# Scatter edge pass: three small working arrays moved out of SBUF into spare PSUM columns

A Trainium2 kernel in raw Bass, reviewed for correctness before it was run.

## The reference

~~~python
import numpy as np
import jax
import jax.numpy as jnp
def _softmax(x, axis=-1):
    return jax.nn.softmax(x, axis=axis)
def _gelu(x):
    return jax.nn.gelu(x, approximate=True)
def _silu(x):
    return jax.nn.silu(x)
def _sigmoid(x):
    return jax.nn.sigmoid(x)
def _layernorm(x, axis=-1, eps=1e-05):
    m = jnp.mean(x, axis=axis, keepdims=True)
    v = jnp.var(x, axis=axis, keepdims=True)
    return (x - m) / jnp.sqrt(v + eps)
def _scatter_add(tgt, idx, src, axis=0):
    return tgt.at[idx].add(src)
def _segment_sum(src, seg, n):
    return jax.ops.segment_sum(src, seg, n)
kernel_name = 'mk_gnn_preln_d4_gnn_r8_3448a7'
def setup_inputs(seed: int=0):
    np.random.seed(seed)
    _w = jnp.asarray
    def _rec_inputs():
        import jax
        import jax.numpy as jnp
        _gk = jax.random.key(seed)
        x = 0.4998 + 0.2887 * jax.random.normal(jax.random.fold_in(_gk, 1), (12500, 16), jnp.float32)
        _s = jax.random.randint(jax.random.fold_in(_gk, 2), (200000,), 0, 12500, jnp.int32)
        _d = jax.random.randint(jax.random.fold_in(_gk, 3), (200000,), 0, 12500, jnp.int32)
        _loop = jnp.arange(12500, dtype=jnp.int32)
        src = jnp.concatenate([_s, _d, _loop])
        dst = jnp.concatenate([_d, _s, _loop])
        _o = jnp.argsort(dst, stable=True)
        src = src[_o]
        dst = dst[_o]
        edge_attr_16 = -0.00010739 + 0.99994 * jax.random.normal(jax.random.fold_in(_gk, 12), (412500, 16), jnp.float32)
        edge_attr_6 = jax.random.uniform(jax.random.fold_in(_gk, 13), (412500, 6), jnp.float32, 0.0, 1)
        edge_attr_8 = -5.3897e-05 + 0.999841 * jax.random.normal(jax.random.fold_in(_gk, 14), (412500, 8), jnp.float32)
        edge_type_90 = jax.random.randint(jax.random.fold_in(_gk, 16), (412500,), 0, 90, jnp.int32)
        edge_weight = jax.random.uniform(jax.random.fold_in(_gk, 17), (412500,), jnp.float32, 0.0, 1)
        node_vec1 = -0.00472126 + 0.997171 * jax.random.normal(jax.random.fold_in(_gk, 18), (12500, 1), jnp.float32)
        return (x, src, dst, edge_attr_16, edge_attr_6, edge_attr_8, edge_type_90, edge_weight, node_vec1)
    x, src, dst, edge_attr_16, edge_attr_6, edge_attr_8, edge_type_90, edge_weight, node_vec1 = _rec_inputs()
    def _L0_gnn_setup():
        import jax, jax.numpy as jnp
        import numpy as np
        N_NODES = 12500
        key = jax.random.key(seed)
        k1, k2, k3, k4 = jax.random.split(key, 4)
        E = 400000
        D = 16
        x = jax.random.uniform(k1, (N_NODES, D), dtype=jnp.float32)
        edge_index = jax.random.randint(k2, (2, E), 0, N_NODES, dtype=jnp.int64)
        edge_probs = jax.random.uniform(k3, (E,), dtype=jnp.float32)
        weight = jnp.ones((D,), dtype=jnp.float32)
        self_loop_weight = jnp.asarray(0.1, dtype=jnp.float32)
        return {'x': x, 'edge_index': edge_index, 'edge_probs': edge_probs, 'weight': weight, 'self_loop_weight': self_loop_weight}
    _L0_gnn_all = _L0_gnn_setup()
    _L0_gnn_in = {k: v for k, v in _L0_gnn_all.items() if k in ('weight', 'self_loop_weight')}
    del _L0_gnn_all
    def _L1_gnn_setup():
        import jax, jax.numpy as jnp
        import numpy as np
        N_NODES = 12500
        N_EDGES = 400000
        D_NODE = 16
        D_EDGE = 8
        D_HIDDEN = 16
        key = jax.random.key(seed)
        ks = jax.random.split(key, 8)
        node_features = jax.random.normal(ks[0], (N_NODES, D_NODE), dtype=jnp.float32)
        edge_attr_e3nn = jax.random.normal(ks[1], (N_EDGES, D_EDGE), dtype=jnp.float32)
        node_attr_scalar_raw = jax.random.normal(ks[2], (N_NODES, 1), dtype=jnp.float32)
        W_msg_tp = jax.random.normal(ks[3], (D_NODE, D_EDGE, D_HIDDEN), dtype=jnp.float32)
        W_msg_lin = jax.random.normal(ks[4], (D_HIDDEN, D_HIDDEN), dtype=jnp.float32)
        W_upd_tp = jax.random.normal(ks[5], (D_NODE, D_HIDDEN, D_HIDDEN), dtype=jnp.float32)
        W_upd_lin = jax.random.normal(ks[6], (D_HIDDEN, D_NODE), dtype=jnp.float32)
        edge_index = jax.random.randint(ks[7], (2, N_EDGES), 0, N_NODES, dtype=jnp.int64)
        return {'node_features': node_features, 'edge_attr_e3nn': edge_attr_e3nn, 'node_attr_scalar_raw': node_attr_scalar_raw, 'W_msg_tp': W_msg_tp, 'W_msg_lin': W_msg_lin, 'W_upd_tp': W_upd_tp, 'W_upd_lin': W_upd_lin, 'edge_index': edge_index}
    _L1_gnn_all = _L1_gnn_setup()
    _L1_gnn_in = {k: v for k, v in _L1_gnn_all.items() if k in ('W_msg_tp', 'W_msg_lin', 'W_upd_tp', 'W_upd_lin')}
    del _L1_gnn_all
    def _L2_gnn_setup():
        import jax, jax.numpy as jnp
        import numpy as np
        N, E, IN, OUT, R, B = (6250, 100000, 16, 16, 90, 30)
        key = jax.random.key(seed)
        ks = jax.random.split(key, 9)
        h = jax.random.normal(ks[0], (N, IN), dtype=jnp.float32)
        he = jax.random.normal(ks[1], (E, IN), dtype=jnp.float32)
        Ws = jax.random.normal(ks[2], (OUT, IN), dtype=jnp.float32) * 0.1
        Wa = jax.random.normal(ks[3], (1, 3 * OUT), dtype=jnp.float32) * 0.1
        weight = jax.random.normal(ks[4], (B, IN, OUT), dtype=jnp.float32) * 0.1
        w_comp = jax.random.normal(ks[5], (R, B), dtype=jnp.float32) * 0.1
        src = jax.random.randint(ks[6], (E,), 0, N)
        dst = jax.random.randint(ks[7], (E,), 0, N)
        rel_type = jax.random.randint(ks[8], (E,), 0, R)
        return {'h': h, 'he': he, 'Ws': Ws, 'Wa': Wa, 'weight': weight, 'w_comp': w_comp, 'src': src, 'dst': dst, 'rel_type': rel_type}
    _L2_gnn_all = _L2_gnn_setup()
    _L2_gnn_in = {k: v for k, v in _L2_gnn_all.items() if k in ('Ws', 'Wa', 'weight', 'w_comp')}
    del _L2_gnn_all
    def _L3_gnn_setup():
        import jax, jax.numpy as jnp
        import numpy as np
        LATENT = 16
        KDIM = 128
        EDIM = 6
        DEPTH = 4
        N_NODES = 6250
        N_EDGES = 100000
        def _kernel_net(edge_attr, kW1, kb1, kW2, kb2, kW3, kb3):
            h = jax.nn.gelu(edge_attr @ kW1 + kb1)
            h = jax.nn.gelu(h @ kW2 + kb2)
            return h @ kW3 + kb3
        key = jax.random.key(seed)
        ks = jax.random.split(key, 12)
        inp = {'nodes': jax.random.normal(ks[0], (N_NODES, LATENT), dtype=jnp.float32), 'edge_index': jax.random.randint(ks[1], (2, N_EDGES), 0, N_NODES, dtype=jnp.int64), 'edge_attr': jax.random.uniform(ks[2], (N_EDGES, EDIM), dtype=jnp.float32), 'kW1': jax.random.normal(ks[3], (EDIM, KDIM), dtype=jnp.float32) / np.sqrt(EDIM), 'kb1': jnp.zeros((KDIM,), dtype=jnp.float32), 'kW2': jax.random.normal(ks[4], (KDIM, KDIM), dtype=jnp.float32) / np.sqrt(KDIM), 'kb2': jnp.zeros((KDIM,), dtype=jnp.float32), 'kW3': jax.random.normal(ks[5], (KDIM, LATENT * LATENT), dtype=jnp.float32) / np.sqrt(KDIM), 'kb3': jnp.zeros((LATENT * LATENT,), dtype=jnp.float32), 'root_W': jax.random.normal(ks[6], (DEPTH, LATENT, LATENT), dtype=jnp.float32) / np.sqrt(LATENT), 'root_b': jnp.zeros((DEPTH, LATENT), dtype=jnp.float32)}
        return inp
    _L3_gnn_all = _L3_gnn_setup()
    _L3_gnn_in = {k: v for k, v in _L3_gnn_all.items() if k in ('kW1', 'kb1', 'kW2', 'kb2', 'kW3', 'kb3', 'root_W', 'root_b')}
    del _L3_gnn_all
    return {'x': x, 'src': src, 'dst': dst, 'edge_attr_16': edge_attr_16, 'edge_attr_6': edge_attr_6, 'edge_attr_8': edge_attr_8, 'edge_type_90': edge_type_90, 'edge_weight': edge_weight, 'node_vec1': node_vec1, 'L0_gnn_weight': _L0_gnn_in['weight'], 'L0_gnn_self_loop_weight': _L0_gnn_in['self_loop_weight'], 'L1_gnn_W_msg_tp': _L1_gnn_in['W_msg_tp'], 'L1_gnn_W_msg_lin': _L1_gnn_in['W_msg_lin'], 'L1_gnn_W_upd_tp': _L1_gnn_in['W_upd_tp'], 'L1_gnn_W_upd_lin': _L1_gnn_in['W_upd_lin'], 'L2_gnn_Ws': _L2_gnn_in['Ws'], 'L2_gnn_Wa': _L2_gnn_in['Wa'], 'L2_gnn_weight': _L2_gnn_in['weight'], 'L2_gnn_w_comp': _L2_gnn_in['w_comp'], 'L3_gnn_kW1': _L3_gnn_in['kW1'], 'L3_gnn_kb1': _L3_gnn_in['kb1'], 'L3_gnn_kW2': _L3_gnn_in['kW2'], 'L3_gnn_kb2': _L3_gnn_in['kb2'], 'L3_gnn_kW3': _L3_gnn_in['kW3'], 'L3_gnn_kb3': _L3_gnn_in['kb3'], 'L3_gnn_root_W': _L3_gnn_in['root_W'], 'L3_gnn_root_b': _L3_gnn_in['root_b']}
def reference(x, src, dst, edge_attr_16, edge_attr_6, edge_attr_8, edge_type_90, edge_weight, node_vec1, L0_gnn_weight, L0_gnn_self_loop_weight, L1_gnn_W_msg_tp, L1_gnn_W_msg_lin, L1_gnn_W_upd_tp, L1_gnn_W_upd_lin, L2_gnn_Ws, L2_gnn_Wa, L2_gnn_weight, L2_gnn_w_comp, L3_gnn_kW1, L3_gnn_kb1, L3_gnn_kW2, L3_gnn_kb2, L3_gnn_kW3, L3_gnn_kb3, L3_gnn_root_W, L3_gnn_root_b):
    import jax
    import jax.numpy as jnp
    def _L0_gnn_ref(x, edge_index, edge_probs, weight, self_loop_weight):
        import jax, jax.numpy as jnp
        import numpy as np
        N_NODES = 12500
        src = edge_index[0]
        dst = edge_index[1]
        messages = x[src] * edge_probs[:, None] * weight
        out = jax.ops.segment_sum(messages, dst, num_segments=N_NODES)
        out = out + x * self_loop_weight
        return jnp.clip(x + out, 0.0, 1.0)
    def _L1_gnn_ref(node_features, edge_attr_e3nn, node_attr_scalar_raw, W_msg_tp, W_msg_lin, W_upd_tp, W_upd_lin, edge_index):
        import jax, jax.numpy as jnp
        import numpy as np
        N_NODES = 12500
        N_EDGES = 400000
        D_NODE = 16
        D_EDGE = 8
        D_HIDDEN = 16
        n_nodes = node_features.shape[0]
        row = edge_index[0]
        col = edge_index[1]
        norm_msg_tp = 1.0 / np.float32(np.sqrt(D_NODE * D_EDGE))
        norm_upd_tp = 1.0 / np.float32(np.sqrt(D_NODE * D_HIDDEN))
        norm_lin = 1.0 / np.float32(np.sqrt(D_HIDDEN))
        x_j = node_features[col]
        m = jnp.einsum('ei,ej,ijh->eh', x_j, edge_attr_e3nn, W_msg_tp) * norm_msg_tp
        m = jax.nn.silu(m)
        m = m @ W_msg_lin * norm_lin
        agg = jax.ops.segment_sum(m, row, num_segments=n_nodes)
        u = jnp.einsum('ni,nh,ihk->nk', node_features, agg, W_upd_tp) * norm_upd_tp
        u = jax.nn.silu(u)
        u = u @ W_upd_lin * norm_lin
        return node_features + u
    def _L2_gnn_ref(h, he, Ws, Wa, weight, w_comp, src, dst, rel_type):
        import jax, jax.numpy as jnp
        import numpy as np
        N, E, IN, OUT, R, B = (6250, 100000, 16, 16, 90, 30)
        n_nodes, in_dim = h.shape
        num_bases, _, out_dim = weight.shape
        num_rels = w_comp.shape[0]
        V = weight.reshape(in_dim, num_bases, out_dim)
        W_rel = jnp.matmul(w_comp, V).reshape(num_rels, in_dim, out_dim)
        h_src = h[src]
        z_src = h_src @ Ws.T
        z_dst = h[dst] @ Ws.T
        z_e = he @ Ws.T
        e = jnp.concatenate([z_src, z_e, z_dst], axis=1) @ Wa.T
        msg = jnp.einsum('ei,eio->eo', h_src, W_rel[rel_type]) * e
        h_out = jax.ops.segment_sum(msg, dst, num_segments=n_nodes)
        return h_out
    def _L3_gnn_ref(nodes, edge_attr, kW1, kb1, kW2, kb2, kW3, kb3, root_W, root_b, edge_index):
        import jax, jax.numpy as jnp
        import numpy as np
        LATENT = 16
        KDIM = 128
        EDIM = 6
        DEPTH = 4
        N_NODES = 6250
        N_EDGES = 100000
        def _kernel_net(edge_attr, kW1, kb1, kW2, kb2, kW3, kb3):
            h = jax.nn.gelu(edge_attr @ kW1 + kb1)
            h = jax.nn.gelu(h @ kW2 + kb2)
            return h @ kW3 + kb3
        src, dst = (edge_index[0], edge_index[1])
        n = nodes.shape[0]
        w = _kernel_net(edge_attr, kW1, kb1, kW2, kb2, kW3, kb3).reshape(-1, LATENT, LATENT)
        deg = jax.ops.segment_sum(jnp.ones((src.shape[0],), nodes.dtype), dst, num_segments=n)
        inv_deg = jnp.where(deg > 0, 1.0 / jnp.maximum(deg, 1.0), 0.0)[:, None]
        for i in range(DEPTH):
            msg = jnp.einsum('ei,eio->eo', nodes[src], w)
            agg = jax.ops.segment_sum(msg, dst, num_segments=n)
            agg = agg * inv_deg
            nodes = jax.nn.gelu(agg + nodes @ root_W[i] + root_b[i])
        return nodes
    edge_index = jnp.stack([src, dst])
    h = jnp.maximum(_layernorm(x, axis=-1), 0.0)
    x = x + _L0_gnn_ref(h, edge_index, edge_weight, L0_gnn_weight, L0_gnn_self_loop_weight)
    h = jnp.maximum(_layernorm(x, axis=-1), 0.0)
    x = x + _L1_gnn_ref(h, edge_attr_8, node_vec1, L1_gnn_W_msg_tp, L1_gnn_W_msg_lin, L1_gnn_W_upd_tp, L1_gnn_W_upd_lin, edge_index)
    h = jnp.maximum(_layernorm(x, axis=-1), 0.0)
    x = x + _L2_gnn_ref(h, edge_attr_16, L2_gnn_Ws, L2_gnn_Wa, L2_gnn_weight, L2_gnn_w_comp, src, dst, edge_type_90)
    h = jnp.maximum(_layernorm(x, axis=-1), 0.0)
    x = x + _L3_gnn_ref(h, edge_attr_6, L3_gnn_kW1, L3_gnn_kb1, L3_gnn_kW2, L3_gnn_kb2, L3_gnn_kW3, L3_gnn_kb3, L3_gnn_root_W, L3_gnn_root_b, edge_index)
    return x
_drawn_inputs = setup_inputs
def setup_inputs(seed=0):
    import zlib
    import numpy as np
    out = dict(_drawn_inputs(seed))
    spreads = {'L0_gnn_weight': (1.0, 0.2),
     'L3_gnn_kb1': (0.0, 0.1),
     'L3_gnn_kb2': (0.0, 0.1),
     'L3_gnn_kb3': (0.0, 0.1),
     'L3_gnn_root_b': (0.0, 0.1)}
    factors = {}
    for name, (base, spread) in spreads.items():
        noise = np.random.default_rng([zlib.crc32(name.encode()), seed]).standard_normal(out[name].shape)
        drawn = base * np.exp(spread * noise) if base else spread * noise
        out[name] = jnp.asarray(drawn.astype(out[name].dtype))
    for name, factor in factors.items():
        out[name] = (out[name] * factor).astype(out[name].dtype)
    return out
~~~

## The kernel before

This version passed the check below.

Parts that the change does not touch are left out, as marked.

~~~python
from contextlib import ExitStack, contextmanager
import numpy as np
import concourse.bass as bass
from concourse import mybir
F32 = mybir.dt.float32
I32 = mybir.dt.int32
BF16 = mybir.dt.bfloat16
F16 = mybir.dt.float16
F8 = mybir.dt.float8e4
ALU = mybir.AluOpType
ACT = mybir.ActivationFunctionType
AX = mybir.AxisListType.X
P = 128
N = 12500
E = 412500
D = 16
NQ = -(-N // P)
NP_ = P * NQ
C = 12
G = 4
GROUPS = C // G
HALVES = 2
RING = 4
T = -(-E // (P * C * HALVES)) * C * HALVES
EP = P * T
TURNS = T // (C * HALVES)
DD = D * D
CHUNKS = T // C
CE = C * P
CW = C + 1
TURN_GROUPS = HALVES * GROUPS
GE = G * P
RELS = 90
BASES = 30
KDIM = 128
EDIM = 6
EDGE8 = 8
DEPTH = 4
LN_EPS = 1e-5
OWNERS = P // D
RANGE = NP_ // OWNERS
BANK = 4
RCOLS = RANGE // BANK
KT = -(-RANGE // P)
PIECES = 3
LAST = RANGE - (KT - 1) * P
NEAR = KT // 2
SHARES = tuple(tuple(range(g * KT // GROUPS, (g + 1) * KT // GROUPS)) for g in range(GROUPS))
PLACE_SHIFT = 2.0 ** -12
HOT_SLOPE = 2.0 ** 22
HOT_IS = 2.0 ** -5
ADDED = 8
HOT = C - ADDED
BLOCKS = -(-NQ // 8)
# ... lines 55 to 64 left out
def phase(nc, *names):
    sems = [nc.alloc_semaphore(unique(nc, n)) for n in names]
# ... lines 67 to 76 left out
def build(nc, a, out):
    with ExitStack() as ctx:
        def sb(name, shape, dt=F32, where=ctx):
            return where.enter_context(nc.sbuf_tensor(unique(nc, name), shape, dt))
        def ps(name, shape, where, dt=F32):
            return where.enter_context(nc.psum_tensor(unique(nc, name), shape, dt))
        def dram(name, shape, dt=F32):
            return nc.dram_tensor(name, shape, dt).ap()
# ... lines 85 to 144 left out
        SB = dict(locals())
# ... lines 146 to 179 left out
def constants(nc, a, SB):
# ... lines 181 to 209 left out
    with ExitStack() as ctx:
        ii = ctx.enter_context(nc.sbuf_tensor(unique(nc, "iota_i32"), [P, RANGE], I32))
        with phase(nc, "zeroed", "loaded", "iota_made", "dve_step") as (block, zeroed, loaded, iota_made, dve_step):
            @block.gpsimd
            def _(pool):
                pool.iota(ii[:, :], pattern=[[1, RANGE]], base=0, channel_multiplier=0).then_inc(iota_made, 1)
                pool.wait_ge(dve_step, 3)
                pool.iota(ii[:, 0:1], pattern=[[0, 1]], base=0, channel_multiplier=1).then_inc(iota_made, 1)
# ... lines 218 to 228 left out
            def _(dve):
# ... lines 230 to 245 left out
                c.step(dve.tensor_scalar(g("upper")[:, :], g("iota_row")[:, :], g("iota_col")[:, 0:1], None, ALU.is_gt))
def split_index(dve, c, key, base, whole, rest, t_i, t_f):
    c.step(dve.tensor_scalar(t_f, key, 1.0 / base, None, ALU.mult))
    c.step(dve.tensor_copy(t_i, t_f))
# ... lines 250 to 257 left out
def destinations(nc, a, SB):
    contw, joins = SB["contw"], SB["joins"]
    with ExitStack() as ctx:
        cont = ctx.enter_context(nc.sbuf_tensor(unique(nc, "cont"), [P, T], F32))
        ti = ctx.enter_context(nc.sbuf_tensor(unique(nc, "ends_i32"), [P, T], I32))
        tmp = ctx.enter_context(nc.sbuf_tensor(unique(nc, "ends_tmp"), [P, T], F32))
        tf = ctx.enter_context(nc.sbuf_tensor(unique(nc, "ends_f32"), [P, T], F32))
        small = ctx.enter_context(nc.sbuf_tensor(unique(nc, "ends_small"), [P, 8], F32))
        diag = ctx.enter_context(nc.sbuf_tensor(unique(nc, "first_diag"), [P, P], F32))
        ones = ctx.enter_context(nc.sbuf_tensor(unique(nc, "first_ones"), [P, P], F32))
        later = ctx.enter_context(nc.sbuf_tensor(unique(nc, "later"), [P, P], F32))
        total = ctx.enter_context(nc.psum_tensor(unique(nc, "falls_total"), [P, 1], F32))
        first_row = ctx.enter_context(nc.psum_tensor(unique(nc, "first_row"), [P, P], F32))
# ... lines 271 to 316 left out
def source_places(nc, a, SB):
    with ExitStack() as ctx:
        ti = ctx.enter_context(nc.sbuf_tensor(unique(nc, "starts_i32"), [P, T], I32))
        tf = ctx.enter_context(nc.sbuf_tensor(unique(nc, "starts_f32"), [P, T], F32))
        tmp = ctx.enter_context(nc.sbuf_tensor(unique(nc, "starts_tmp"), [P, T], F32))
# ... lines 322 to 331 left out
def source_rows(nc, a, SB):
    with ExitStack() as ctx:
        def sb(name, shape, dt):
            return ctx.enter_context(nc.sbuf_tensor(unique(nc, name), shape, dt))
# ... lines 336 to 361 left out
def relation_weights(nc, a, SB):
    with ExitStack() as ctx:
        basis = ctx.enter_context(nc.sbuf_tensor(unique(nc, "basis"), [BASES, D, D], F32))
        comp = ctx.enter_context(nc.sbuf_tensor(unique(nc, "comp"), [BASES, RELS], F32))
        made = ctx.enter_context(nc.sbuf_tensor(unique(nc, "rel_made"), [RELS, D, D], F32))
        back = ctx.enter_context(nc.sbuf_tensor(unique(nc, "rel_back"), [RELS, D, D], F32))
        ws = ctx.enter_context(nc.sbuf_tensor(unique(nc, "ws"), [D, D], F32))
        wa = ctx.enter_context(nc.sbuf_tensor(unique(nc, "wa"), [D, 3], F32))
        war = ctx.enter_context(nc.sbuf_tensor(unique(nc, "wa_rep"), [D, 3, P], F32))
        p_rel = ctx.enter_context(nc.psum_tensor(unique(nc, "p_rel"), [RELS, DD], F32))
        wsr = ctx.enter_context(nc.sbuf_tensor(unique(nc, "ws_rep"), [D, OWNERS, D], F32))
        p_vec = ctx.enter_context(nc.psum_tensor(unique(nc, "p_vec"), [P, 3 * D], F32))
        p_col = ctx.enter_context(nc.psum_tensor(unique(nc, "p_col"), [P, 1], F32))
        with phase(nc, "loaded", "rep_made", "pe_done", "copied", "stored", "reloaded", "dve_step") as (
# ... lines 376 to 396 left out
            def _(dve):
                dve.wait_ge(loaded, 64)
                dve.tensor_copy(war[:, :, :], bcast(wa[:, :], 2, P)).then_inc(rep_made, 1)
                dve.tensor_copy(wsr[:, :, :], bcast(ws[:, :], 1, OWNERS)).then_inc(rep_made, 1)
                dve.wait_ge(pe_done, 1)
                dve.tensor_copy(made[:, :, :].rearrange("r i o -> r (i o)"), p_rel[:, :]).then_inc(copied, 1)
# ... lines 403 to 464 left out
def edge_pass(nc, a, SB, kind, table):
    W = 32 if kind == "relational" else 16
    F = 32 if kind == "relational" else 16
    X = {"weighted": 4, "relational": C // 4, "kernel_net": 0, "kernel_kept": 4}[kind]
    FW = D + 1 if kind == "relational" else D
    fold = SB["fold_rel"] if kind == "relational" else SB["fold"]
    XH = -(-X // 4)
    XC = X * P // max(XH, 1)
    J0 = C - X
    AHEAD = 1 if kind == "relational" else 2
    XE = X * P
    EARLY = RING - 1
# ... lines 477 to 481 left out
    with ExitStack() as ctx:
        def sb(name, shape, dt=F32):
            return ctx.enter_context(nc.sbuf_tensor(unique(nc, name), shape, dt))
        def ps(name, shape):
            return ctx.enter_context(nc.psum_tensor(unique(nc, name), shape, F32))
# ... lines 487 to 537 left out
        with phase(nc, *names) as (block, *sems):
            S = dict(zip(names, sems))
# ... lines 540 to 546 left out
            def _(sp):
                def load_whole():
                    for t in range(0, NEAR, 2):
                        sp.dma_start(whole[:, t, :].rearrange("r (o f) -> r o f", o=OWNERS), table_v[t * P:(t + 1) * P, :, :]).then_inc(S["near_in"], 16)
                    for t in range(NEAR, KT - 1, 2):
                        sp.dma_start(whole[:, t, :].rearrange("r (o f) -> r o f", o=OWNERS), table_v[t * P:(t + 1) * P, :, :]).then_inc(S["far_in"], 16)
                    sp.wait_ge(S["whole_clear"], 1)
                    for s in range(PIECES):
                        sp.dma_start(whole[s * LAST:(s + 1) * LAST, KT - 1, :].rearrange("r (o f) -> r o f", o=OWNERS),
                                     table_v[(KT - 1) * P:RANGE, :, :]).then_inc(S["far_in"], 16)
                def load(k, r, q, at):
                    i, b = q * (RING // HALVES) + r // HALVES, r % HALVES
# ... lines 559 to 567 left out
                    if kind == "kernel_kept":
                        for g in range(GROUPS):
                            if not first:
                                sp.wait_ge(w_used, k * 2 - (1 if g < GROUPS - 1 else 0))
                            sp.dma_start(w_in[:, b, g, :], SB["kept"][b][bass.ds(i * GROUPS + g, 1), :, :].rearrange("k p w -> (k p) w")).then_inc(w_landed[b * GROUPS + g], 16)
                    if X and (at is None or at + AHEAD < CHUNKS):
                        sp.wait_ge(S["places_hot"], k + AHEAD)
# ... lines 575 to 587 left out
                def load_places(k, b):
                    sp.dma_start(place_b[:, b, :], SB["place_row"][bass.ds(k * CE + J0 * P, XE)].partition_broadcast(P)).then_inc(place_in[b], 16)
                def load_ranges(k, b):
                    sp.dma_start(range_b[:, b, :], SB["range_row"][bass.ds(k * CE + J0 * P, XE)].partition_broadcast(P)).then_inc(range_in[b], 16)
                def store(k, b):
                    sp.wait_ge(out_made, k + 1)
# ... lines 594 to 733 left out
            def _(act):
# ... lines 735 to 795 left out
                def load_whole():
                    for t in range(1, NEAR, 2):
                        act.dma_start(whole[:, t, :].rearrange("r (o f) -> r o f", o=OWNERS), table_v[t * P:(t + 1) * P, :, :]).then_inc(S["near_in"], 16)
                    for t in range(NEAR + 1, KT - 1, 2):
                        act.dma_start(whole[:, t, :].rearrange("r (o f) -> r o f", o=OWNERS), table_v[t * P:(t + 1) * P, :, :]).then_inc(S["far_in"], 16)
                load_whole()
                if kind == "weighted":
# ... lines 803 to 818 left out
            def _(dve):
# ... lines 820 to 829 left out
                def hot_relations(k, i, b, at):
                    dve.wait_ge(attr_in[b], (i + 1) * 32)
                    if at is None or at >= HALVES:
                        dve.wait_ge(w_made, (k - 1) * GROUPS)
                    dve.tensor_scalar(onehot[:, b, :], types[:, b, :], SB["iota_col"][0:RELS, 0:1], None, ALU.is_equal).then_inc(S["hot_made"], 1)
                def hot_places(i, b, first):
                    k = i * HALVES + b
# ... lines 837 to 847 left out
                def pick(k, b, turn_no, first=False):
# ... lines 849 to 852 left out
                    dve.scalar_tensor_tensor(out=picked[:, :].rearrange("p (h e) -> p h e", h=XH),
                                             in0=range_b[:, b, :].rearrange("p (h e) -> p h e", h=XH), scalar=SB["range_col"][:, 0:1],
                                             in1=in_place[b], op0=ALU.is_equal, op1=ALU.mult).then_inc(S["picked_made"], 1)
                def fetch(k, b, r):
                    rows_x = got[:, r, J0 * W:C * W].rearrange("p (j f) -> p j f", f=W)
# ... lines 858 to 863 left out
                def scan(k, b, first):
# ... lines 865 to 867 left out
                    dve.tensor_tensor_scan(
                        run[:, b, :, :].rearrange("p f j -> p (f j)"), mask[:, b, :, :].rearrange("p f j -> p (f j)"),
                        msg[:, b, :, :].rearrange("p f j -> p (f j)"), 0.0, ALU.mult, ALU.add).then_inc(S["scanned"], 1)
                def idx_ahead(k, r, q, at):
                    if at is None or at + EARLY < CHUNKS:
# ... lines 873 to 1028 left out
def node_slots(nc, SB):
    deg, node_at, stat = SB["inv_deg"], SB["node_at"], SB["stat"]
    incl, has, t2 = stat[:, 0, :], stat[:, 1, :], stat[:, 2, :]
    with ExitStack() as ctx:
        ones = ctx.enter_context(nc.sbuf_tensor(unique(nc, "slot_ones"), [P, NQ], F32))
        spare = ctx.enter_context(nc.sbuf_tensor(unique(nc, "slot_spare"), [P, NQ], F32))
        off = ctx.enter_context(nc.psum_tensor(unique(nc, "slot_off"), [P, 1], F32))
# ... lines 1036 to 1059 left out
def collect(nc, SB, sums, F, depth=None):
    agg, h, tmp = SB["agg"], SB["h"], SB["tmp"]
    with ExitStack() as ctx:
        fixed = ctx.enter_context(nc.sbuf_tensor(unique(nc, "fixed"), [P, F], F32))
        hT = ctx.enter_context(nc.sbuf_tensor(unique(nc, "hT"), [P, 2, P], F32))
        carry = ctx.enter_context(nc.psum_tensor(unique(nc, "carry"), [P, 512], F32))[:, 0:F]
        pt = [ctx.enter_context(nc.psum_tensor(unique(nc, f"pt{k}"), [P, 512], F32))[:, 0:P] for k in range(2)]
        pz = [ctx.enter_context(nc.psum_tensor(unique(nc, f"pz{k}"), [P, 512], F32))[:, 0:P] for k in range(2)]
# ... lines 1068 to 1121 left out
def first_rows(nc, a, SB, table):
    with ExitStack() as ctx:
        head_at = ctx.enter_context(nc.sbuf_tensor(unique(nc, "head_at"), [P, C], I32))
# ... lines 1125 to 1140 left out
def rows_unsorted(nc, a, SB, table):
# ... lines 1142 to 1144 left out
    FOURS = T // G
    with ExitStack() as ctx:
        def sb(name, shape, dt=F32):
            return ctx.enter_context(nc.sbuf_tensor(unique(nc, name), shape, dt))
# ... lines 1149 to 1159 left out
        in_place = ctx.enter_context(nc.psum_tensor(unique(nc, "in_place"), [P, GE], F32))
        in_row = ctx.enter_context(nc.psum_tensor(unique(nc, "in_row"), [P, 512], F32))
        with phase(nc, "zeroed", "table_in", "key_in", "hot_made", "placed", "picked_made", "rows_made", "found_made", "stored", "dve_step") as (
# ... lines 1163 to 1168 left out
            def _(sp):
# ... lines 1170 to 1175 left out
                with when(sp, SB, True):
                    sp.wait_ge(zeroed, 1)
                    for t in range(KT):
                        w = min(P, RANGE - t * P)
                        sp.dma_start(whole[0:w, t, :].rearrange("r (o f) -> r o f", o=OWNERS), parts_v[t * P:t * P + w, :, :]).then_inc(table_in, 16)
                    fours(sp, turn)
                    sp.wait_ge(stored, FOURS * 16)
# ... lines 1183 to 1198 left out
            def _(dve):
                def turn(k, first):
# ... lines 1201 to 1204 left out
                    for t in range(KT):
                        ins = dve.tensor_scalar(hot[:, t, :], place[:, :], SB["lanes"][:, t:t + 1], None, ALU.is_equal)
                    ins.then_inc(hot_made, 1)
                    dve.wait_ge(placed, k + 1)
                    dve.scalar_tensor_tensor(out=picked[:, :], in0=own[:, :], scalar=SB["range_col"][:, 0:1],
                                             in1=in_place[:, :], op0=ALU.is_equal, op1=ALU.mult).then_inc(picked_made, 1)
                    dve.wait_ge(rows_made, k + 1)
                    if not first:
# ... lines 1213 to 1215 left out
                with when(dve, SB, True):
# ... lines 1217 to 1220 left out
                    for s in range(1, PIECES):
                        c.step(dve.tensor_tensor(whole[:, :, :], whole[:, :, :], parts[:, s - 1, :, :], ALU.subtract))
                        c.step(dve.tensor_copy(parts[:, s, :, :], whole[:, :, :]))
                    assert c.n == 2 * PIECES - 1, c.n
                    fours(dve, turn)
def edge_pass_scatter(nc, a, SB):
    SPLITS = 3
    clear_added(nc, SB)
    with ExitStack() as late:
        result = SB["rows"][:, 0:RANGE]
        ctx = late.enter_context(ExitStack())
        def sb(name, shape, dt=F32):
            return ctx.enter_context(nc.sbuf_tensor(unique(nc, name), shape, dt))
        contw = SB["contw"]
        starts_v = SB["starts"][0:EP, :].rearrange("(p t) f -> p (t f)", p=P)
        attr = sb("attr", [P, HALVES, CE])
        st = sb("st", [P, HALVES, C * D])
        stf = sb("stf", [P, HALVES, D, CW])
        mask = sb("mask", [P, HALVES, D, CW])
        rows_f = sb("rows_f", [P, HALVES, D, CW])
        rows_r = sb("rows_r", [P, HALVES, C, D, EDGE8])
        outer = SB["tmp"][:, 0:2 * GE].rearrange("p (n e) -> p n e", n=2)
        act_msg = sb("act_msg", [P, HALVES, C * D])
        owner = sb("owner", [P, OWNERS, HOT], BF16)
        spread = sb("spread", [P, HALVES, HOT, SPLITS, P], BF16)
        hot = sb("hot", [P, HALVES, HOT, RANGE], BF16)
        src_b = SB["rows"][:, :].bitcast(I32)[:, 0:HALVES * ADDED * P].rearrange("p (b e) -> p b e", b=HALVES)
        agg_b = SB["agg"][:, :].bitcast(BF16)
        same = agg_b[:, 0:HALVES * ADDED * P].rearrange("p (b y q) -> p b y q", b=HALVES, y=ADDED)
        before = agg_b[:, HALVES * ADDED * P:(HALVES + 1) * ADDED * P].rearrange("p (y q) -> p y q", y=ADDED)
        cuts = (HALVES + 1) * ADDED * P
        parts = agg_b[:, cuts:cuts + HALVES * SPLITS * C * D].rearrange("p (b s e) -> p b s e", b=HALVES, s=SPLITS)
        rest_at = (cuts + HALVES * SPLITS * C * D) // 2
        rest = SB["agg"][:, rest_at:rest_at + C * D]
        lower = sb("lower", [P, P], BF16)
        key = sb("key", [P, ADDED])
        again = sb("again", [P, ADDED])
        shift = sb("shift", [P, ADDED])
        add_idx = sb("add_idx", [P, HALVES, ADDED], I32)
        add_rows = SB["rows"][:, HALVES * ADDED * P:HALVES * ADDED * (P + D)].rearrange("p (b e) -> p b e", b=HALVES)
        names = ["attr_in0", "attr_in1", "st_in0", "st_in1", "src_in0", "src_in1", "turned", "mask_made", "filled", "repeated", "xrep_made", "outer_made",
                 "msg_made", "silu_made", "cut", "spread_made", "hot_made", "scattered", "same_made", "same_summed", "rows_made",
                 "dve_step", "turn_open", "lower_made", "tails"] + [f"added{y}" for y in range(ADDED)]
        with ExitStack() as pctx:
            acc = [pctx.enter_context(nc.psum_tensor(unique(nc, f"acc{k}"), [P, 512], F32)) for k in range(BANK)]
            xrep = [pctx.enter_context(nc.psum_tensor(unique(nc, f"xrep{k}"), [P, GE], F32)) for k in range(2)]
            msg = pctx.enter_context(nc.psum_tensor(unique(nc, "msg"), [P, 512], F32))
            summed = pctx.enter_context(nc.psum_tensor(unique(nc, "summed"), [P, 512], F32))
            summed_v = summed[:, 0:ADDED * SPLITS * D].rearrange("p (y s f) -> p y s f", s=SPLITS, f=D)
            parts_v = parts.rearrange("p b s (j f) -> p b s j f", f=D)
            with phase(nc, *names) as (block, *sems):
                S = dict(zip(names, sems))
                attr_in, st_in, src_in = ([S[f"{n}0"], S[f"{n}1"]] for n in ("attr_in", "st_in", "src_in"))
                added = [S[f"added{y}"] for y in range(ADDED)]
                src_flat = a["src_row"].rearrange("p t -> (p t)")
                def chunks(eng, body, first, last):
                    for k in range(first):
                        body(k, k % HALVES, k // HALVES, k)
# ... lines 1279 to 1284 left out
                def _(sp):
                    def load(k, b, i, at):
# ... lines 1287 to 1292 left out
                        if at is None or at >= HALVES:
                            sp.wait_ge(S["same_made"], k - 1)
                        sp.dma_start(src_b[:, b, :], src_flat[bass.ds(k * CE + HOT * P, ADDED * P)].partition_broadcast(P)).then_inc(src_in[b], 16)
                    chunks(sp, load, HALVES, 0)
                @block.gpsimd
                def _(pool):
                    def add(k, b, i, at):
                        pool.wait_ge(S["rows_made"], k + 1)
                        half = ADDED // 2
                        for tables in (range(0, half), range(half, ADDED)):
                            if at is None or at >= 1:
                                for y in tables:
# ... lines 1305 to 1314 left out
                def _(pe):
# ... lines 1316 to 1334 left out
                    def scatter(k, b, j):
                        if j == 0:
                            pe.wait_ge(S["spread_made"], k + 1)
                        pe.wait_ge(S["hot_made"], k * HOT + j + 1)
                        for s in range(SPLITS):
                            for c in range(BANK):
# ... lines 1341 to 1368 left out
                    for b in range(HALVES):
                        k = CHUNKS - HALVES + b
                        sum_same(k, b, k)
                        for j in range(HOT):
                            scatter(k, b, j)
                @block.scalar
                def _(act):
# ... lines 1376 to 1386 left out
                    def silu(k, b, at):
                        act.wait_ge(S["msg_made"], k * GROUPS + GROUPS)
                        if at is None or at >= HALVES:
                            act.wait_ge(S["cut"], k - 1)
                        act.activation(act_msg[:, b, :], msg[:, 0:C * D], ACT.Silu, scale=float(1.0 / np.float32(np.sqrt(D * EDGE8)))).then_inc(S["silu_made"], 1)
                    def turn(k, b, i, at):
                        if at is None or at + 1 < CHUNKS:
                            repeat(k + 1, 1 - b, None if at is None else at + 1)
                        silu(k, b, at)
                        if at is None or at + 2 < CHUNKS:
                            take_starts(k + 2, b, i + 1, None if at is None else at + 2)
                    for k in range(HALVES):
                        take_starts(k, k, 0, k)
                    repeat(0, 0, 0)
                    chunks(act, turn, HALVES, HALVES)
                @block.vector
                def _(dve):
                    dve.tensor_scalar(lower[:, :], SB["iota_row"][:, :], SB["iota_col"][:, 0:1], None, ALU.is_lt).then_inc(S["lower_made"], 1)
                    dve.wait_ge(S["lower_made"], 1)
                    def fill(k, b, c, at):
                        dve.wait_ge(S["mask_made"], k + 1)
                        if at is None or at >= HALVES:
                            dve.wait_ge(S["repeated"], k - 1)
                        if at == 0:
                            c.step(dve.tensor_copy(stf[:, b, :, 0:2], bcast(SB["head"][:, :], 2, 2)))
                        else:
                            c.step(dve.tensor_copy(stf[:, b, :, 0:1], rows_f[:, 1 - b, :, C:CW]))
# ... lines 1414 to 1424 left out
                    def cut(k, b, c, at):
# ... lines 1426 to 1429 left out
                        c.step(dve.tensor_copy(parts[:, b, 0, :], m))
                        c.step(dve.tensor_tensor(rest, m, parts[:, b, 0, :], ALU.subtract))
                        c.step(dve.tensor_copy(parts[:, b, 1, :], rest))
                        c.step(dve.tensor_tensor(rest, rest, parts[:, b, 1, :], ALU.subtract))
                        c.step(dve.tensor_copy(parts[:, b, 2, :], rest))
                        dve.sem_inc(S["cut"], 1)
                    def spread_out(k, b, c, at):
                        if at is None or at >= HALVES:
                            dve.wait_ge(S["scattered"], k - 1)
                        c.step(dve.tensor_tensor(owner[:, :, :], bcast(SB["srange"][:, bass.ds(k * C, HOT)], 1, OWNERS),
                                                 bcast(SB["iota_row"][:, 0:OWNERS], 2, HOT), ALU.is_equal))
                        for s in range(SPLITS):
                            ins = dve.tensor_tensor(
                                spread[:, b, :, s, :].rearrange("p j (o f) -> p j o f", o=OWNERS),
                                bcast(parts[:, b, s, 0:HOT * D].rearrange("p (j f) -> p j f", f=D), 2, OWNERS),
                                bcast(owner[:, :, :].rearrange("p o j -> p j o"), 3, D), ALU.mult)
                        c.step(ins)
                        dve.sem_inc(S["spread_made"], 1)
                    def places(k, b, tiles):
                        for j in tiles:
                            dve.tensor_scalar(hot[:, b, j, :], SB["iota_place"][:, :], SB["splace"][:, bass.ds(k * C + j, 1)],
                                              None, ALU.is_equal).then_inc(S["hot_made"], 1)
                    def first_of_same(k, b, i, c, at):
                        last_tiles = bass.ds(k * C + HOT, ADDED)
                        c.step(dve.scalar_tensor_tensor(out=key[:, :], in0=SB["srange"][:, last_tiles], scalar=float(RANGE),
                                                        in1=SB["splace"][:, last_tiles], op0=ALU.mult, op1=ALU.add))
                        dve.wait_ge(src_in[b], i * 16 + 16)
                        c.step(dve.tensor_tensor(same[:, b, :, :], src_b[:, b, :].rearrange("p (y q) -> p y q", q=P), bcast(key[:, :], 2, P), ALU.is_equal))
                        dve.sem_inc(S["same_made"], 1)
                        c.step(dve.tensor_tensor(before[:, :, :], same[:, b, :, :], bcast(lower[:, :], 1, ADDED), ALU.mult))
                        c.step(dve.tensor_reduce(again[:, :], before[:, :, :], AX, ALU.max))
                        c.step(dve.tensor_scalar(shift[:, :], key[:, :], SB["iota_col"][:, 0:1], float(NP_), ALU.subtract, ALU.subtract))
                        c.step(dve.tensor_tensor(shift[:, :], shift[:, :], again[:, :], ALU.mult))
                        if at is None or at >= HALVES:
                            for y in range(ADDED):
                                dve.wait_ge(added[y], (k - 1) * 16)
                        c.step(dve.tensor_tensor(add_idx[:, b, :], key[:, :], shift[:, :], ALU.subtract))
                    def take_rows(k, b):
                        dve.wait_ge(S["same_summed"], k + 1)
                        dve.tensor_reduce(add_rows[:, b, :].rearrange("p (y f) -> p y f", f=D),
                                          summed_v.rearrange("p y s f -> p y f s"), AX, ALU.add).then_inc(S["rows_made"], 1)
                    PREPARE = 5 + 2 + 7
                    def turn(k, b, i, at):
                        c = Chain(dve, S["dve_step"], base=4 + (k - 1) * (PREPARE + 2) if at is None or at >= 1 else 4)
                        behind = at is None or at >= 1
                        late = None if at is None else at - 1
# ... lines 1476 to 1488 left out
                        if behind:
                            places(k - 1, 1 - b, range(2, HOT))
                        for g in range(3, GROUPS):
                            product(k, b, i, g, at)
# ... lines 1493 to 1514 left out
def clear_added(nc, SB):
    zeros = SB["agg"]
    with phase(nc, "zeroed", "stored") as (block, zeroed, stored):
# ... lines 1518 to 1521 left out
        def _(sp):
            sp.wait_ge(zeroed, 1)
            for y, table in enumerate(SB["added"]):
                sp.dma_start(table[0:NP_, :].rearrange("(p q) f -> p (q f)", p=P), zeros[:, 0:NQ * D]).then_inc(stored, 16)
                sp.dma_start(table[NP_:NP_ + P, :], zeros[:, 0:D]).then_inc(stored, 16)
            sp.wait_ge(stored, 16 * 2 * ADDED)
def take_added(nc, SB):
    agg, halves = SB["agg"][:, 0:NQ * D], [SB["rows"][:, b * NQ * D:(b + 1) * NQ * D] for b in range(2)]
    with phase(nc, "table_in0", "table_in1", "taken") as (block, table_in0, table_in1, taken):
        table_in = (table_in0, table_in1)
        @block.sync
        def _(sp):
            for y in range(ADDED):
                if y >= 2:
                    sp.wait_ge(taken, y - 1)
                sp.dma_start(halves[y % 2], SB["added"][y][0:NP_, :].rearrange("(p q) f -> p (q f)", p=P)).then_inc(table_in[y % 2], 16)
        @block.vector
        def _(dve):
# ... lines 1540 to 1544 left out
def turn_sums(nc, SB, result, agg3, only_unsorted):
    out_v = SB["scattered"].rearrange("(o r) f -> r o f", o=OWNERS)
    pieces = -(-RANGE // P)
    with ExitStack() as ctx:
        turned = ctx.enter_context(nc.sbuf_tensor(unique(nc, "turned"), [P, pieces, P], F32))
        tp = [ctx.enter_context(nc.psum_tensor(unique(nc, f"tp{k}"), [P, P], F32)) for k in range(2)]
        with phase(nc, "turned_p", "turned_s", "stored", "loaded") as (block, turned_p, turned_s, stored, loaded):
# ... lines 1552 to 1567 left out
            def _(sp):
                with when(sp, SB, only_unsorted):
                    for n in range(pieces):
                        w = min(P, RANGE - n * P)
                        sp.wait_ge(turned_s, n + 1)
                        sp.dma_start(out_v[n * P:n * P + w, :, :], turned[0:w, n, :].rearrange("r (o f) -> r o f", o=OWNERS)).then_inc(stored, 16)
                    sp.wait_ge(stored, 16 * pieces)
                    sp.dma_start(agg3, SB["scattered"].rearrange("(p q) f -> p q f", p=P)).then_inc(loaded, 16)
                    sp.wait_ge(loaded, 16)
def sum_unsorted(nc, a, SB, sums, F):
    SPLITS = 3
    HOTS = 8
    PARTS = F // D
    TURNED = -(-RANGE // P)
    out_v = SB["scattered"].rearrange("(o r) f -> r o f", o=OWNERS)
    with ExitStack() as ctx:
        def sb(name, shape, dt=F32):
            return ctx.enter_context(nc.sbuf_tensor(unique(nc, name), shape, dt))
# ... lines 1586 to 1599 left out
        acc = [ctx.enter_context(nc.psum_tensor(unique(nc, f"acc{k}"), [P, 512], F32)) for k in range(BANK)]
        tp = [ctx.enter_context(nc.psum_tensor(unique(nc, f"tp{k}"), [P, 512], F32)) for k in range(2)]
        with phase(nc, "loaded", "spread_made", "hot_made", "hot_used", "dve_step", "summed", "turned_p", "turned_s", "stored", "back") as (
# ... lines 1603 to 1608 left out
            def _(sp):
                def part_sums(part):
                    def load(k, first):
                        if part or not first:
                            sp.wait_ge(hot_used, (part * CHUNKS + k) * C)
                        src = sums[0:EP, :].rearrange("(p t) f -> p t f", p=P)
                        sp.dma_start(msg[:, :, :], src[:, bass.ts(k, C), part * D:(part + 1) * D]).then_inc(loaded, 16)
                        sp.dma_start(keys_i[:, :], a["dst"][:, bass.ts(k, C)]).then_inc(loaded, 16)
                    chunks(sp, load)
                    for n in range(TURNED):
                        w = min(P, RANGE - n * P)
                        sp.wait_ge(turned_s, part * TURNED + n + 1)
                        sp.dma_start(out_v[n * P:n * P + w, :, :], turned[0:w, n, :].rearrange("r (o f) -> r o f", o=OWNERS)).then_inc(stored, 16)
                    sp.wait_ge(stored, 16 * TURNED * (part + 1))
                    agg3 = SB["agg"][:, 0:NQ * F].rearrange("p (q f) -> p q f", f=F)[:, :, part * D:(part + 1) * D]
# ... lines 1624 to 1629 left out
            def _(pe):
                def part_sums(part):
# ... lines 1632 to 1640 left out
                    if part:
                        pe.wait_ge(summed, part)
                    for c in range(BANK):
                        pe.matmul(acc[c][:, 0:RCOLS], SB["zero_b"][:, 0:P], SB["zero_b"][:, 0:RCOLS], start=True, stop=False, skip_group_check=True)
                    chunks(pe, scatter)
                    pe.wait_ge(summed, part + 1)
                    for n in range(TURNED):
                        w = min(P, RANGE - n * P)
# ... lines 1649 to 1655 left out
            def _(dve):
                def part_sums(part):
                    def prepare(k, first):
# ... lines 1659 to 1678 left out
                        for j in range(C):
                            if part or not (first and j < HOTS):
                                dve.wait_ge(hot_used, n * C + (j - HOTS + 1))
                            dve.tensor_scalar(hot[:, j % HOTS, :], SB["iota_place"][:, :], place[:, j:j + 1],
                                              None, ALU.is_equal).then_inc(hot_made, 1)
                        assert c.n == 18, c.n
                    chunks(dve, prepare)
# ... lines 1686 to 1688 left out
                    for c in range(BANK):
                        ins = dve.tensor_copy(result[:, c * RCOLS:(c + 1) * RCOLS], acc[c][:, 0:RCOLS])
                    ins.then_inc(summed, 1)
                    if part:
                        dve.wait_ge(stored, 16 * TURNED * part)
# ... lines 1694 to 1700 left out
def node_update_1(nc, SB):
# ... lines 1702 to 1705 left out
    with ExitStack() as ctx:
        aggT = ctx.enter_context(nc.sbuf_tensor(unique(nc, "aggT"), [P, 2, P], F32))
        linT = ctx.enter_context(nc.sbuf_tensor(unique(nc, "linT"), [P, 2, P], F32))
        prod = ctx.enter_context(nc.sbuf_tensor(unique(nc, "uprod"), [P, 8, DD], F32))
        u = ctx.enter_context(nc.sbuf_tensor(unique(nc, "u"), [P, 2, P], F32))
        us = ctx.enter_context(nc.sbuf_tensor(unique(nc, "us"), [P, 2, P], F32))
        usT = ctx.enter_context(nc.sbuf_tensor(unique(nc, "usT"), [P, 2, P], F32))
        p1 = ctx.enter_context(nc.psum_tensor(unique(nc, "up1"), [P, 512], F32))
        p2 = ctx.enter_context(nc.psum_tensor(unique(nc, "up2"), [P, 512], F32))
        pm = [ctx.enter_context(nc.psum_tensor(unique(nc, f"upm{k}"), [P, 4 * DD], F32)) for k in range(2)]
# ... lines 1716 to 1811 left out
def node_update_3(nc, SB, table):
    h, tmp, agg = SB["h"], SB["tmp"], SB["agg"]
    HALF = NQ // 2
    with phase(nc, "scaled", "summed", "made", "stored") as (block, scaled, summed, made, stored):
        @block.vector
        def _(dve):
            for n in range(2):
# ... lines 1819 to 1821 left out
                dve.wait_ge(scaled, n + 1)
                dve.tensor_tensor(tmp[:, cols], tmp[:, cols], agg[:, cols], ALU.add).then_inc(summed, 1)
        @block.scalar
        def _(act):
            for n in range(2):
                cols = slice(n * HALF * D, (n + 1) * HALF * D)
                act.wait_ge(summed, n + 1)
                act.activation(h[:, cols], tmp[:, cols], ACT.Gelu_apprx_tanh).then_inc(made, 1)
        @block.sync
# ... lines 1831 to 1898 left out
def kernel(**inputs):
# ... lines 1900 to 1903 left out
    for name, v in layout(inputs).items():
        arrays[f"in_{name}"] = v
        aps[name] = nc.dram_tensor(f"in_{name}", v.shape, mybir.dt.from_np(v.dtype), kind="ExternalInput").ap()
    out = nc.dram_tensor("out_nodes", (N, D), F32, kind="ExternalOutput").ap()
# ... lines 1908 to 1911 left out
~~~

## The change

The change frees SBUF in `edge_pass_scatter` by dropping the buffers `owner`, `lower` and `key`. They become float32 views of columns that the `msg` and `summed` PSUM tensors allocate but never use: `owner` and `key` sit behind the 192 message columns, and `lower` takes the last 128 columns of `summed`. The Vector engine still makes and consumes all three, and every instruction keeps its place, its step count and its semaphores.

~~~diff
--- before.py
+++ after.py
@@ -1240,9 +1240,8 @@
         rows_f = sb("rows_f", [P, HALVES, D, CW])
         rows_r = sb("rows_r", [P, HALVES, C, D, EDGE8])
         outer = SB["tmp"][:, 0:2 * GE].rearrange("p (n e) -> p n e", n=2)
         act_msg = sb("act_msg", [P, HALVES, C * D])
-        owner = sb("owner", [P, OWNERS, HOT], BF16)
         spread = sb("spread", [P, HALVES, HOT, SPLITS, P], BF16)
         hot = sb("hot", [P, HALVES, HOT, RANGE], BF16)
         src_b = SB["rows"][:, :].bitcast(I32)[:, 0:HALVES * ADDED * P].rearrange("p (b e) -> p b e", b=HALVES)
         agg_b = SB["agg"][:, :].bitcast(BF16)
@@ -1251,10 +1250,8 @@
         cuts = (HALVES + 1) * ADDED * P
         parts = agg_b[:, cuts:cuts + HALVES * SPLITS * C * D].rearrange("p (b s e) -> p b s e", b=HALVES, s=SPLITS)
         rest_at = (cuts + HALVES * SPLITS * C * D) // 2
         rest = SB["agg"][:, rest_at:rest_at + C * D]
-        lower = sb("lower", [P, P], BF16)
-        key = sb("key", [P, ADDED])
         again = sb("again", [P, ADDED])
         shift = sb("shift", [P, ADDED])
         add_idx = sb("add_idx", [P, HALVES, ADDED], I32)
         add_rows = SB["rows"][:, HALVES * ADDED * P:HALVES * ADDED * (P + D)].rearrange("p (b e) -> p b e", b=HALVES)
@@ -1265,8 +1262,11 @@
             acc = [pctx.enter_context(nc.psum_tensor(unique(nc, f"acc{k}"), [P, 512], F32)) for k in range(BANK)]
             xrep = [pctx.enter_context(nc.psum_tensor(unique(nc, f"xrep{k}"), [P, GE], F32)) for k in range(2)]
             msg = pctx.enter_context(nc.psum_tensor(unique(nc, "msg"), [P, 512], F32))
             summed = pctx.enter_context(nc.psum_tensor(unique(nc, "summed"), [P, 512], F32))
+            owner = msg[:, C * D:C * D + OWNERS * HOT].rearrange("p (o j) -> p o j", o=OWNERS)
+            key = msg[:, C * D + OWNERS * HOT:C * D + OWNERS * HOT + ADDED]
+            lower = summed[:, 512 - P:512]
             summed_v = summed[:, 0:ADDED * SPLITS * D].rearrange("p (y s f) -> p y s f", s=SPLITS, f=D)
             parts_v = parts.rearrange("p b s (j f) -> p b s j f", f=D)
             with phase(nc, *names) as (block, *sems):
                 S = dict(zip(names, sems))
@@ -1400,9 +1400,9 @@
                     repeat(0, 0, 0)
                     chunks(act, turn, HALVES, HALVES)
                 @block.vector
                 def _(dve):
-                    dve.tensor_scalar(lower[:, :], SB["iota_row"][:, :], SB["iota_col"][:, 0:1], None, ALU.is_lt).then_inc(S["lower_made"], 1)
+                    dve.tensor_scalar(lower, SB["iota_row"][:, :], SB["iota_col"][:, 0:1], None, ALU.is_lt).then_inc(S["lower_made"], 1)
                     dve.wait_ge(S["lower_made"], 1)
                     def fill(k, b, c, at):
                         dve.wait_ge(S["mask_made"], k + 1)
                         if at is None or at >= HALVES:
@@ -1435,36 +1435,36 @@
                         dve.sem_inc(S["cut"], 1)
                     def spread_out(k, b, c, at):
                         if at is None or at >= HALVES:
                             dve.wait_ge(S["scattered"], k - 1)
-                        c.step(dve.tensor_tensor(owner[:, :, :], bcast(SB["srange"][:, bass.ds(k * C, HOT)], 1, OWNERS),
+                        c.step(dve.tensor_tensor(owner, bcast(SB["srange"][:, bass.ds(k * C, HOT)], 1, OWNERS),
                                                  bcast(SB["iota_row"][:, 0:OWNERS], 2, HOT), ALU.is_equal))
                         for s in range(SPLITS):
                             ins = dve.tensor_tensor(
                                 spread[:, b, :, s, :].rearrange("p j (o f) -> p j o f", o=OWNERS),
                                 bcast(parts[:, b, s, 0:HOT * D].rearrange("p (j f) -> p j f", f=D), 2, OWNERS),
-                                bcast(owner[:, :, :].rearrange("p o j -> p j o"), 3, D), ALU.mult)
+                                bcast(owner.rearrange("p o j -> p j o"), 3, D), ALU.mult)
                         c.step(ins)
                         dve.sem_inc(S["spread_made"], 1)
                     def places(k, b, tiles):
                         for j in tiles:
                             dve.tensor_scalar(hot[:, b, j, :], SB["iota_place"][:, :], SB["splace"][:, bass.ds(k * C + j, 1)],
                                               None, ALU.is_equal).then_inc(S["hot_made"], 1)
                     def first_of_same(k, b, i, c, at):
                         last_tiles = bass.ds(k * C + HOT, ADDED)
-                        c.step(dve.scalar_tensor_tensor(out=key[:, :], in0=SB["srange"][:, last_tiles], scalar=float(RANGE),
+                        c.step(dve.scalar_tensor_tensor(out=key, in0=SB["srange"][:, last_tiles], scalar=float(RANGE),
                                                         in1=SB["splace"][:, last_tiles], op0=ALU.mult, op1=ALU.add))
                         dve.wait_ge(src_in[b], i * 16 + 16)
-                        c.step(dve.tensor_tensor(same[:, b, :, :], src_b[:, b, :].rearrange("p (y q) -> p y q", q=P), bcast(key[:, :], 2, P), ALU.is_equal))
+                        c.step(dve.tensor_tensor(same[:, b, :, :], src_b[:, b, :].rearrange("p (y q) -> p y q", q=P), bcast(key, 2, P), ALU.is_equal))
                         dve.sem_inc(S["same_made"], 1)
-                        c.step(dve.tensor_tensor(before[:, :, :], same[:, b, :, :], bcast(lower[:, :], 1, ADDED), ALU.mult))
+                        c.step(dve.tensor_tensor(before[:, :, :], same[:, b, :, :], bcast(lower, 1, ADDED), ALU.mult))
                         c.step(dve.tensor_reduce(again[:, :], before[:, :, :], AX, ALU.max))
-                        c.step(dve.tensor_scalar(shift[:, :], key[:, :], SB["iota_col"][:, 0:1], float(NP_), ALU.subtract, ALU.subtract))
+                        c.step(dve.tensor_scalar(shift[:, :], key, SB["iota_col"][:, 0:1], float(NP_), ALU.subtract, ALU.subtract))
                         c.step(dve.tensor_tensor(shift[:, :], shift[:, :], again[:, :], ALU.mult))
                         if at is None or at >= HALVES:
                             for y in range(ADDED):
                                 dve.wait_ge(added[y], (k - 1) * 16)
-                        c.step(dve.tensor_tensor(add_idx[:, b, :], key[:, :], shift[:, :], ALU.subtract))
+                        c.step(dve.tensor_tensor(add_idx[:, b, :], key, shift[:, :], ALU.subtract))
                     def take_rows(k, b):
                         dve.wait_ge(S["same_summed"], k + 1)
                         dve.tensor_reduce(add_rows[:, b, :].rearrange("p (y f) -> p y f", f=D),
                                           summed_v.rearrange("p y s f -> p y f s"), AX, ALU.add).then_inc(S["rows_made"], 1)
~~~

## The check

The check is the build for the chip, then a run in the instruction-level simulator with its race detector on. The run must end, and the outputs must be finite and agree with the reference within bounds. The ways it can end:

A. it passes
B. a data race: two accesses to the same memory (SBUF, PSUM or DRAM) that nothing orders, a PSUM bank conflict among them
C. a semaphore race: a wait that different increments can meet, or an increment or clear that is not ordered with a wait and can change what the wait sees
D. deadlock or hang: instructions wait on each other for ever, whether the build finds the cycle, the simulator stops, or the run times out
E. NaN or inf turns up in an output or on the way
F. wrong values: finite, but they differ from the reference by more than the check allows
G. a read of memory that was never written or still holds another tile's data, or an access out of bounds
H. the build refuses the kernel: no space, an operand or instruction that the hardware rules do not allow, or a check of the builder such as low-precision accumulation
I. the chip stops the program with an error

## The review, before the run

**Space and overlap.** C*D = 192, OWNERS*HOT = 8*4 = 32 and ADDED = 8. In `msg`, `owner` takes columns 192–223 and `key` takes 224–231, while Silu reads only `msg[:, 0:C * D]`. `summed_v` covers 8*3*16 = 384 columns and `lower` takes 384–511. No bytes overlap. Banks total 4 `acc` + 2 `xrep` + `msg` + `summed` = 8, as before.

**Operand rules.** All PSUM writes are now float32, so the 4-byte write rule holds. No changed Vector instruction has two PSUM tensor inputs:
- `parts` with `owner`: only `owner` is in PSUM.
- `src_b` with `key`: only `key` is in PSUM.
- `same` with `lower`: only `lower` is in PSUM.
- `key` with `shift`: only `key` is in PSUM.

GpSimd and DMA touch none of the three. Slices and broadcasts keep their shapes.

**Numerics.** `owner` and `lower` hold 0 or 1, and `key` was already float32. Nothing loses precision.

**Written-bits.** A starting matmul clears bits over the 2 KiB bank, not data (the Trainium skill, "PSUM — Partial Sum Buffer"). `lower`, written once before the loop, should therefore survive later matmuls into `summed`. Some risk remains if the simulator models this differently.

**Same-engine order.** `key`, `owner`, `same`, `before` and `shift` still go through `c.step`. `lower` is followed by `dve.wait_ge(S["lower_made"], 1)`. PREPARE = 5 + 2 + 7 still matches the steps, so semaphore counts do not change.

**Bank sharing between engines.** This is the real change. Previously Vector never touched the `msg` bank for these values: the Tensor engine fills it and Scalar reads it in `act.activation(act_msg[:, b, :], msg[:, 0:C * D], ...)`. Vector read `summed` only in `take_rows`, behind `same_summed`. The same skill page says that two engines in one bank and quadrant collide even at disjoint columns, and that ordering must be by bank. All these tiles span 128 partitions, so they share all four quadrants.

*`summed` / `lower`.* `first_of_same` executes `dve.sem_inc(S["same_made"], 1)`. Its very next instruction is the `before` multiply, which reads `lower`. `same_made` exists to let the Tensor engine use `same` and write `summed` (`sum_same`). The old placement was safe because `lower` was in SBUF. Now the release comes one instruction too early: the reader of the bank follows the signal that lets its writer begin. `same_summed` is waited on in `take_rows`, and that wait does not protect this read. The Tensor engine may run `sum_same` later in its own stream, but being late is not an order.

*`msg` / `owner`, `key`.* The Vector turn is pipelined. It issues `product(k, ...)` for chunk k while preparing chunk k−1 (`places(k - 1, 1 - b, range(2, HOT))` between products). Each `outer_made` lets the Tensor engine write its group of `msg` for chunk k. `spread_out(k - 1)` waits only on `scattered`. `first_of_same` waits only on `src_in` and `added`. Neither waits for `msg_made` or `silu_made` of chunk k. `cut` depends on the previous Silu, which orders nothing against the current products. The writes of `owner` and `key`, the three `spread` reads, and the `same`, `shift` and `add_idx` reads can therefore meet a matmul write or the Silu read in that bank.

In the other direction, the Tensor engine would have to wait until Vector finished with `owner` and `key` before the next product. No wait was added on any engine. Some left-out Tensor waits could order a few of these pairs by transitivity. Covering every pair on every trip is unlikely, because the schedule is built to overlap them.

**Least trust.** The read of `lower` directly after the `same_made` increment, then `owner` in `msg` among the products.

The main doubt is whether the detector judges PSUM by bank or by bytes. By bytes, the code looks clean.

A 0.14, B 0.73, C 0.01, D 0.01, E 0.01, F 0.04, G 0.03, H 0.02, I 0.01

Forecast: B

## The result

The version failed with a data race.

~~~text
PsumBankConflict: PSUM bank conflict (core 0): DVE WRITE(msg_5205) and the earlier PE WRITE(msg_5205) both use PSUM bank 6, partitions 0-31, and nothing orders them: the earlier instruction is PE instruction #14360 and engine DVE is only synchronized with PE instructions through #14356. Two engines may not access one 2048-byte PSUM bank within the same 32-partition quadrant at the same time, reads included and whether or not their bytes overlap (here partitions 0-127 on PE and 0-127 on DVE): the bank is one single-ported RAM per partition and the hardware does not arbitrate. On trn2 the NEFF runs to completion and NRT reports TRAINIUM_NC_ERROR_TYPE_PSUM_COLLISION (NRT_EXEC_COMPLETED_WITH_ERR, code 1004), a colliding read can return corrupted data and a colliding Activation or DVE write is mostly dropped; measured for every pairing of a PE write, an Activation read or write and a DVE read or write in one block, clean across quadrants and across banks. Order the two with a semaphore wait, or put them on different banks. (neuron-cc's scheduler fences such pairs, in a pass concourse does not run; Tile serializes the accesses to each PSUM bank.)
Prior Instruction I-5512 :  PE Matmult out=[dt.float32@msg_5205_set+48:[[512, 128], [1, 16]]] in=[dt.float32@w_msg_79_set:[[16, 128], [1, 16]], dt.float32@tmp_52_set+896:[[1568, 128], [1, 128]]] start_tensor_calc=True stop_tensor_calc=True tile_size=(128, 128) tile_position=(0, 0)  update:S[msg_made_5219]++1
Current Instruction I-6239 : DVE TensorTensor out=[dt.float32@msg_5205_set+192:[[512, 128], [1, 32]]] in=[dt.float32@srange_92_set:[[3240, 128], [0, 8], [1, 4]], dt.float32@iota_row_65_set:[[128, 128], [1, 8], [0, 4]]] op=AluOpType.is_equal  update:S[dve_step_5228]++1
~~~

## Why

**The fault.** The change places two Vector-engine work arrays in a PSUM bank that the Tensor engine is filling at the time:

`owner = msg[:, C * D:C * D + OWNERS * HOT].rearrange("p (o j) -> p o j", o=OWNERS)`
`key = msg[:, C * D + OWNERS * HOT:C * D + OWNERS * HOT + ADDED]`

Their columns are free, but a [128, 512] float32 tensor is exactly one bank. Four `acc` and two `xrep` tensors precede `msg`, so `msg` is bank 6, as the tool says.

**The two instructions.** The current one writes `msg` from column 192, 32 elements per partition, by `is_equal` on `srange` and `iota_row`. That is the `owner` step of `spread_out`. `srange` appears with no offset, which reads as `bass.ds(k * C, HOT)` with k = 0.

The earlier one writes 16 columns of `msg` from column 48, which is message tile 3, the last tile of group 0. Its operand is `tmp` + 896 = 512 + 3·128, tile 3 of the second half of `outer`. If the two halves alternate over GROUPS = 3 groups per chunk, group 0 falls on the second half for odd chunks. That fits chunk 1.

**Order of events.** The Vector engine prepares chunk k−1 among the products of chunk k (`late = None if at is None else at - 1`). A product for chunk 1 is handed over, and the Tensor engine multiplies it into `msg` and increments `msg_made`. The Vector engine goes on to `spread_out` for chunk 0. For an early trip the printed `spread_out` shows no wait on another engine: its wait is under `if at is None or at >= HALVES`, and is on `scattered`.

The preceding `cut` can order the Vector engine behind the Silu of chunk 0, and so behind that chunk's message matmuls, but not behind chunk 1's. The message agrees: the Vector engine is synchronised through PE #14356 and the conflicting matmul is #14360. Four instructions fit one group of G = 4 tiles, if each tile is one matmul.

In the old version `owner` was in SBUF, so this lack of order did no harm.

**What else the evidence leaves open.** The tool reports one pair. `key` shares the bank, and its accesses in `first_of_same` have no printed wait on `msg_made` either. A Silu read of `msg[:, 0:C * D]` could also meet these accesses. `lower` is a separate case in `summed`: `before` reads it directly after `dve.sem_inc(S["same_made"], 1)`. The run does not show whether any of these also conflicts. `PREPARE = 5 + 2 + 7` matches the step counts of `cut`, `spread_out` and `first_of_same` in that order. On that order the `owner` write is the first of the moved accesses in the pipelined part, which would explain why it was reported.

**Repair.** None is shown. The repair the evidence supports is to restore `owner`, `key` and `lower` as SBUF tensors. That is the version before, which passed the check. It removes the shared bank itself, so it is a cure. It costs 64 + 32 + 256 = 352 bytes per partition.

Moving back only `owner` would remove the reported pair; whether the rest would then pass is not run. Keeping the arrays in `msg` would need Vector's accesses to `owner` and `key` to be ordered against the Tensor engine's matmuls into it, for example by a wait that puts them behind the matmuls already released. The Silu read on the Scalar engine would have to be ordered against those accesses too. That would serialise work the schedule is built to overlap (not run).

The bf16-to-float32 change and the dropped `[:, :]` indexing have nothing to do with the failure.

## On a chip

Yes, whenever the two accesses really coincide. The Trainium skill, "PSUM — Partial Sum Buffer", says such a collision in one bank and quadrant is not arbitrated, ends the run with status 1004 even at disjoint columns, and mostly drops the Vector write; a dropped `owner` write would spread messages by stale owners. How often the timing would line up in this kernel is not shown.

## The review in hindsight

The review forecast B and described the pair the tool reported. The deciding step was to treat sharing a bank, not sharing bytes, as the hazard, and then to follow the pipelining: `product(k, ...)` is issued while chunk k−1 is prepared, and "`spread_out(k - 1)` waits only on `scattered`".

Its ranking was not settled by the run. It gave least trust to "The read of `lower` directly after the `same_made` increment, then `owner` in `msg` among the products." The reported pair is the second of these, and the run neither confirms nor clears the first. The step counts in `PREPARE = 5 + 2 + 7` match `cut`, `spread_out`, `first_of_same` in that order, which suggests that the `owner` write is reached before `before` reads `lower`.

Its remaining doubt, whether the detector judges by bank or by bytes, is settled by the message: "reads included and whether or not their bytes overlap".

## What to carry to other kernels

When a scratch array moves into unused columns of a PSUM tensor, treat every access to it as an access to the whole bank in each quadrant it spans. List every engine that touches that bank and find the semaphore wait that orders each pair, in both directions. In a software-pipelined loop, check against the chunk already released to the other engine, not only the chunk being worked on: waits that were sufficient for SBUF scratch need not cover the bank's other users.
